# A change to a kernel

A Trainium2 kernel in raw Bass. Each change is traced through the code before it is run; then its result is given, and at the end why.

## The inputs

From the reference program:

~~~python
kernel_name = 'mk_sandwich_d1_jaxref_r4_263028'
_drawn_inputs = setup_inputs
def setup_inputs(seed: int=0):
    np.random.seed(seed)
    _w = jnp.asarray
    def _L0_attn_setup():
        import jax, jax.numpy as jnp
        import numpy as np
        B, S, DM = (2, 512, 512)
        H, KVH, HD = (16, 4, 128)
        REP = H // KVH
        ROPE_BASE = 10000.0
        EPS = 1e-06
        def _rope_tables(seq_len, dim):
            inv_freq = 1.0 / ROPE_BASE ** (jnp.arange(0, dim, 2, dtype=jnp.float32) / dim)
            t = jnp.arange(seq_len, dtype=jnp.float32)
            freqs = jnp.outer(t, inv_freq)
            emb = jnp.concatenate([freqs, freqs], -1)
            return (jnp.cos(emb), jnp.sin(emb))
        def _rotate_half(x):
            d = x.shape[-1] // 2
            return jnp.concatenate([-x[..., d:], x[..., :d]], axis=-1)
        key = jax.random.key(seed)
        k0, k1, k2, k3, k4 = jax.random.split(key, 5)
        w = lambda k, o, i: jax.random.normal(k, (o, i), jnp.float32) * (1.0 / np.sqrt(i))
        return {'x': jax.random.normal(k0, (B, S, DM), jnp.float32), 'Wq': w(k1, H * HD, DM), 'Wk': w(k2, KVH * HD, DM), 'Wv': w(k3, KVH * HD, DM), 'Wo': w(k4, DM, H * HD)}
    _L0_attn_in = _L0_attn_setup()
    def _L0_ffn_setup():
        import jax, jax.numpy as jnp
        import numpy as np
        def _sparsify_2to4(h):
            B, S, I = h.shape
            g = h.reshape(B, S, I // 4, 4)
            a = jnp.abs(g)
            _, idx = jax.lax.top_k(a, 2)
            pos = jnp.arange(4)
            mask = (pos == idx[..., 0:1]) | (pos == idx[..., 1:2])
            return (g * mask.astype(g.dtype)).reshape(B, S, I)
        key = jax.random.key(seed)
        k1, k2, k3, k4 = jax.random.split(key, 4)
        B, S, H, I = (4, 512, 512, 2048)
        x = jax.random.normal(k1, (B, S, H), dtype=jnp.float32)
        w_gate = jax.random.normal(k2, (H, I), dtype=jnp.float32) / np.sqrt(H)
        w_up = jax.random.normal(k3, (H, I), dtype=jnp.float32) / np.sqrt(H)
        w_down = jax.random.normal(k4, (I, H), dtype=jnp.float32) / np.sqrt(I)
        return {'x': x, 'w_gate': w_gate, 'w_up': w_up, 'w_down': w_down}
    _L0_ffn_in = _L0_ffn_setup()
    _d = {'L0_attn_x': _L0_attn_in['x'], 'L0_attn_Wq': _L0_attn_in['Wq'], 'L0_attn_Wk': _L0_attn_in['Wk'], 'L0_attn_Wv': _L0_attn_in['Wv'], 'L0_attn_Wo': _L0_attn_in['Wo'], 'L0_ffn_w_gate': _L0_ffn_in['w_gate'], 'L0_ffn_w_up': _L0_ffn_in['w_up'], 'L0_ffn_w_down': _L0_ffn_in['w_down']}
    _x0 = _d['L0_attn_x']
    _d['L0_attn_x'] = jax.random.normal(jax.random.fold_in(jax.random.key(seed), 1), (2, 1024, 512), dtype=_x0.dtype)
    del _x0
    return _d
def setup_inputs(seed=0):
    import zlib
    import numpy as np
    out = dict(_drawn_inputs(seed))
    spreads = {}
    factors = {}
    for name, (base, spread) in spreads.items():
        noise = np.random.default_rng([zlib.crc32(name.encode()), seed]).standard_normal(out[name].shape)
        drawn = base * np.exp(spread * noise) if base else spread * noise
        out[name] = jnp.asarray(drawn.astype(out[name].dtype))
    for name, factor in factors.items():
        out[name] = (out[name] * factor).astype(out[name].dtype)
    return out
~~~

## The kernel

This version passes the check below. Parts that the changes do not touch are left out, as marked.

~~~python
import math
from contextlib import ExitStack
import numpy as np
import concourse.bass as bass
from concourse import mybir
ALU = mybir.AluOpType
ACT = mybir.ActivationFunctionType
F32 = mybir.dt.float32
F32R = mybir.dt.float32r
BF16 = mybir.dt.bfloat16
P = 128
B, S, DM = 2, 1024, 512
KVH, REP = 4, 4
W = 512
KT = DM // P
TT = S // P
HALF = P // 2
NU = 4
UNITS = B * NU
SLOTS = UNITS * 8
# ... lines 21 to 27 left out
RING_W, RING_R = 4, 3
RING = 5
EDGE = 8 * NU
# ... lines 31 to 35 left out
    return s if s <= 64 else 66
def tick_f(n):
# ... lines 38 to 50 stand in the diff
    return (n - EDGE) // 4, n % 4
def unit_free(v):
    k, j = v // 7, v % 7
# ... lines 54 to 60 stand in the diff
    half, a = sum_place(r)
# ... lines 62 to 69 stand in the diff
    b, c = i // TT, i % TT
    return 31 + c if b else c - 1 if c > 1 else -1
# ... lines 72 to 75 left out
def row_loads(p):
    return sum(from_rows(i) for i in range(p + 1))
JOBS = [(kind, b, t) for kind, b in (("in", 0), ("in", 1), ("res", 0), ("mid", 0), ("res", 1), ("mid", 1),
                                     ("out", 0), ("out", 1)) for t in range(TT)]
TURNS = [j for j in JOBS if j[0] in ("in", "mid")]
# ... lines 81 to 104 left out
LATER = JOBS[TT:-TT]
# ... lines 106 to 110 left out
def weight_plan():
# ... lines 112 to 139 left out
                if j == 0 and u:
                    plan += down
# ... lines 142 to 152 stand in the diff
    return 4 * v + (2 * i + h if i else 1 - h)
class Gate:
# ... lines 155 to 157 left out
    def wait_ge(self, semaphore, count):
        if count > self.passed.get(id(semaphore), 0):
            self.passed[id(semaphore)] = count
            self.engine.wait_ge(semaphore, count)
def build(nc, x, wq, wk, wv, wo, wg, wu, wd, cos_t, sin_t, causal, eye, x1, v_rest, s_keep, w_keep, out):
    with ExitStack() as ctx:
# ... lines 164 to 170 left out
        def sem(name):
            return ctx.enter_context(nc.semaphore(name))
# ... lines 173 to 184 left out
        stage = sb("stage", [P, RING_W, W])
# ... lines 186 to 227 left out
        def pair_landed(gate, j):
            if j >= BY_DVE:
                gate.wait_ge(ld_xq, 64 * (j - BY_DVE + 1))
        def query_lows(gate, j):
            gate.wait_ge(dve_fl, 1)
            gate.wait_ge(pool_fl, j)
# ... lines 234 to 244 left out
        B11, B21, B12, B22, T1, T3, T2, T4 = [(Xh[:, a, c:c + 2, :], Xl[:, a, c:c + 2, :]) for a in (2, 3, 0, 1)
                                              for c in (0, 2)]
        raw_t1, raw_t3 = part[:, 0, 0:2, :], part[:, 0, 2:4, :]
        raw_t2, raw_t4 = stage[:, 0:2, :], stage[:, 2:4, :]
# ... lines 249 to 254 left out
        def hid1(u, i, h):
            if i > 1:
                return stage[:, 2 * (i - 2) + h, :]
# ... lines 258 to 268 left out
        def down_raw(u, i):
            return raw_odd[i][:, :] if u % 2 else raw_even[:, i, :]
        def bank(name):
            return ctx.enter_context(nc.psum_tensor(name, [P, W], F32))
        psS, psY, psSt = [bank(name) for name in ("bank_s", "bank_y", "bank_st")]
        psOD = ctx.enter_context(nc.psum_tensor("bank_od", [P, 2, W], F32))
        psO, psD = psOD[:, 0, :], psOD[:, 1, :]
        psQ = ctx.enter_context(nc.psum_tensor("bank_q", [P, 2, W], F32))
# ... lines 277 to 283 stand in the diff
                return (psY[:, :], psO)[i]
            return psT[:, :] if v_slot(i) % 2 else psQ[:, 1, :]
# ... lines 286 to 296 stand in the diff
            else:
                gate.wait_ge(dve_hl, 2 * d + i - 1)
# ... lines 299 to 301 left out
        def turn_bank(k):
            if k < TT:
                return [psS, psO, psD, psY, psS, psY, psSt, psT][k]
            return psT if k < 3 * TT else psX[k % 2]
# ... lines 306 to 310 left out
        ld_w = [sem(f"ld_w{i}") for i in range(RING_W)]
# ... lines 312 to 315 left out
        st_end = sem("st_end")
# ... lines 317 to 323 stand in the diff
        pool_rs = sem("pool_rs")
# ... lines 325 to 330 left out
        dve_xl = sem("dve_xl")
# ... lines 332 to 345 left out
        dve_den, dve_share, dve_al, dve_y = [sem(n) for n in ("dve_den", "dve_share", "dve_al", "dve_y")]
# ... lines 347 to 351 left out
        dve_s1, dve_ss, act_ss, pool_ss = [sem(n) for n in ("dve_s1", "dve_ss", "act_ss", "pool_ss")]
        dve_t, act_t, pool_t = sem("dve_t"), sem("act_t"), sem("pool_t")
        ld_r = [sem(f"ld_r{i}") for i in range(RING)]
        st_k = [sem(f"st_k{i}") for i in range(8)]
        ld_d = [sem(f"ld_d{i}") for i in range(4)]
        act_d, pool_d = sem("act_d"), sem("pool_d")
        pe_gx, pe_ux = sem("pe_gx"), sem("pe_ux")
        act_n, act_s, act_aa = sem("act_n"), sem("act_s"), sem("act_aa")
        dve_cg, dve_cu, dve_hx = sem("dve_cg"), sem("dve_cu"), sem("dve_hx")
# ... lines 361 to 363 left out
        dve_yf = sem("dve_yf")
# ... lines 365 to 372 left out
        def rows_wait(gate, job):
            if job[0] == "in" and job[1] == 0:
                gate.wait_ge(ld_in[job[2]], 16)
            elif job in ENDING:
                gate.wait_ge(ld_end[job[2]], 16)
            else:
                i = ROWS.index(job)
# ... lines 380 to 386 stand in the diff
            kind, u, i = piece
            if kind == "v":
                return Xh[:, 3 - 2 * u, i, :], Xl[:, 3 - 2 * u, i, :]
            if kind == "d":
                return down_weight(u, i)
            if kind == "o":
                return Oh[:, i, :], Ol[:, i, :]
            i = {"q": i, "k": 4, "g": i, "u": 4 + i}[kind]
            return Wh[i], Wl[i]
        def sums_kept(gate, half):
            for buffer in ((0, 1) if half == 3 else (2, 3)):
                gate.wait_ge(st_s[buffer], 32 * sum(sum_buffer(r) == buffer for r in range(ROUNDS)))
        def hid1_free(gate, u, i, h):
            if i < 2 and u == NU + 1:
                gate.wait_ge(pool_hl, 2 * EDGE // 4)
                gate.wait_ge(dve_hl, 2 * EDGE // 4)
            elif i < 2 and u > NU + 1:
                gate.wait_ge(pool_hl, 4 * (u - 2) + 2 * h + i + 1)
            elif i < 2:
                gate.wait_ge(pe_u, EDGE)
                gate.wait_ge(st_k[5 if i else 7], 32 * NU)
            elif u == NU:
                gate.wait_ge(pool_t, 4)
            else:
                gate.wait_ge(dve_hl, 4 * (u - 1) + 2 * h + i - 1)
        @block.sync
        def _(sp):
            g = Gate(sp)
            def load_piece(k):
                kind, u, i = PLAN[k][0]
                src = {"q": wq, "o": wo, "g": wg, "u": wu, "d": wd}
# ... lines 418 to 424 stand in the diff
                i = ROWS.index(job)
                if i >= RING_R:
                    old = ROWS[i - RING_R]
                    if old in TURNS:
                        g.wait_ge(pe_xt, TURNS.index(old) + 1)
# ... lines 430 to 435 left out
                sp.dma_start(xr[:, i % RING_R, :], src[b, t * P:(t + 1) * P, :]).then_inc(ld_row[i % RING_R], 16)
            def stores(job):
                i = ROWS.index(job)
                return 16 * sum(j in ADDS for j in ROWS[i % RING_R:i + 1:RING_R])
            def load_last(t):
# ... lines 441 to 444 left out
                sp.dma_start(rows_of(("out", 1, t)), x1[1, t * P:(t + 1) * P, :]).then_inc(ld_end[t], 16)
            def load_sums(r):
# ... lines 447 to 451 left out
                to = sum_raw(r).rearrange("p j (i c) -> p j i c", i=2)
                for i in range(2):
                    sp.dma_start(to[:, :, i, :], (wu if up else wg)[k // 2, 2 * (k % 2) + i].rearrange(
                        "p (j c) -> p j c", j=2)).then_inc(ld_s[buffer], 16)
            def store_sums(r):
                g.wait_ge(pool_ss, r + 1)
                for n, of in enumerate(sum_split(r)):
                    sp.dma_start(s_keep[r, n].rearrange("j p w -> p j w"), of.bitcast(F32)).then_inc(st_s[sum_buffer(r)], 16)
            def load_unit(v):
# ... lines 461 to 464 left out
                else:
                    side, count = unit_free(v - RING)
                    g.wait_ge(pe_ux if side == "u" else pe_gx, count)
# ... lines 468 to 471 left out
                for n, to in enumerate((w_hi, w_lo)):
                    of = s_keep[2 * k + j % 2, n, j // 4] if 1 < j < 6 else w_keep[k, min(j, 2), n]
                    sp.dma_start(to[:, i, :].bitcast(F32), of).then_inc(ld_r[i], 16)
# ... lines 475 to 481 stand in the diff
                    else:
                        to = w_keep[2 * u + i // 2, 1 if up else 0, n]
                    sp.dma_start(to, of.bitcast(F32)).then_inc(st_k[4 * up + i], 16)
            def load_down(u, i):
                g.wait_ge(pe_d, 8 * u if (u, i) == (NU, 3) else 8 * (u - 1))
                if i == 3 and u == NU + 1:
                    g.wait_ge(pe_u, EDGE)
                    g.wait_ge(st_k[6], 32 * NU)
                sp.dma_start(down_raw(u, i), wd[u % NU, i]).then_inc(ld_d[i], 16)
            def store_last(t):
                if t < TT - 4:
                    g.wait_ge(pool_add, ADDS.index(("out", 1, t)) + 1)
                else:
                    g.wait_ge(dve_out, CLOSING.index(t) + 1)
                sp.dma_start(out[1, t * P:(t + 1) * P, :], rows_of(("out", 1, t))).then_inc(st_end, 16)
            def store_rows(job):
# ... lines 498 to 500 left out
                to = x1 if kind == "res" else out
                sp.dma_start(to[b, t * P:(t + 1) * P, :], xr[:, i % RING_R, :]).then_inc(st_row[i % RING_R], 16)
            def pair_rows(j):
                _, part, _, whole = pair_of(j)
# ... lines 505 to 508 left out
                for h in range(2):
                    for a in range(2):
                        sp.dma_start(whole[a * HALF:(a + 1) * HALF, h, :],
                                     part[h * HALF:(h + 1) * HALF, a, :]).then_inc(ld_xq, 16)
            def store_values(i):
                g.wait_ge(act_v, i + 1)
                sp.dma_start(v_rest[i // TT, i % TT, :, :], fresh[i % 2][:, P:W]).then_inc(st_v[i % 2], 16)
            def load_values(p, part):
# ... lines 517 to 523 left out
                sp.dma_start(Vr[:, 2 * part:2 * part + 2, 0:P], rows).then_inc(ld_v[part], 16)
            def tables(a):
                half = slice(a * W, (a + 1) * W)
                sp.dma_start(cosb[:, a, :], cos_t[:, half]).then_inc(tab_ld[a], 16)
                sp.dma_start(sinb[:, a, :], sin_t[:, half]).then_inc(tab_ld[a], 16)
            def rows_in(t):
                sp.dma_start(Y[:, t, :], x[0, t * P:(t + 1) * P, :]).then_inc(ld_in[t], 16)
            rows_in(0)
            rows_in(1)
            sp.dma_start(ident[:, :], eye).then_inc(ident_ld, 16)
# ... lines 534 to 544 left out
            sp.dma_start(mask[:, :], causal).then_inc(mask_ld, 16)
# ... lines 546 to 621 left out
            for i in range(RING_R):
                g.wait_ge(st_row[i], 16 * sum(j in ADDS for j in ROWS[i::RING_R]))
            g.wait_ge(st_end, 16 * TT)
        @block.tensor
        def _(pe):
# ... lines 627 to 637 left out
            def project_first():
# ... lines 639 to 641 left out
                g.wait_ge(act_wh, 2)
# ... lines 643 to 647 left out
                for i in range(2):
# ... lines 649 to 655 left out
                    g.wait_ge(dve_xl, 4)
# ... lines 657 to 660 left out
            def turn(job):
                k = TURNS.index(job)
# ... lines 663 to 667 left out
                if k < TT:
                    g.wait_ge(dve_xl, k - 3)
# ... lines 670 to 676 stand in the diff
                for kk in range(KT):
                    ins = pe.transpose(ps[:, kk * P:(kk + 1) * P], xn[:, kk * P:(kk + 1) * P], ident[:, :])
                ins.then_inc(pe_xt, 1)
            def keys(p):
                split_wait(g, ("k", p // 2, 0))
                g.wait_ge(dve_xl, 4 * (p // 8 * 2 + p % 2 + 1))
# ... lines 683 to 687 left out
                g.wait_ge(dve_xl, turned[0])
                project(psT[:, :], 4, p // 8 * 2 + p % 2).then_inc(pe_k, 1)
            def values(i):
                b, c, s = i // TT, i % TT, v_slot(i)
                half, t = 2 * b + c // 4, slice(c % 4 * P, c % 4 * P + P)
                g.wait_ge(dve_xl, 4 * (half + 1))
                if s >= 0 and s % 2 == 0:
                    g.wait_ge(dve_q, 3 * ((s + 4) // 2 + 1))
                elif s >= 0:
                    g.wait_ge(act_v, made[0])
                    g.wait_ge(dve_xl, turned[0])
# ... lines 699 to 711 left out
            def turn_keys(p):
                g.wait_ge(dve_kf, p + 1)
                g.wait_ge(dve_xl, turned[0])
# ... lines 715 to 719 left out
            def queries(i):
                u, p, j = i // 8, i // 4, i // 2
                split_wait(g, ("q", u, i % 4))
                g.wait_ge(dve_xl, 4 * (p // 8 * 2 + p % 2 + 1))
# ... lines 724 to 728 left out
            def output(m):
                if 0 <= m < SLOTS:
                    g.wait_ge(dve_al, m + 1)
                    g.wait_ge(dve_y, m)
# ... lines 733 to 743 left out
            def gate(n):
                u, p = n // 8, n // 4
                half = p // 8 * 2 + p % 2
                g.wait_ge(dve_xl, 4 * TT // 2 + 4 * (half + 1))
# ... lines 748 to 795 left out
            def products_5(k):
# ... lines 797 to 799 left out
                product(gX, v + 4, 1, T1, False).then_inc(pe_gx, 1)
                unit_wait(v + 5)
                g.wait_ge(act_n, 6 * k + 4)
                product(uX, v + 5, 1, T1, False).then_inc(pe_ux, 1)
            def products_34(k):
                v = 7 * k
                g.wait_ge(act_n, 6 * k + 5)
                product(gX, v + 4, 0, B22, False).then_inc(pe_gx, 1)
# ... lines 808 to 810 left out
                product(gY, v + 6, 0, T4, False).then_inc(pe_gx, 1)
                g.wait_ge(act_n, 6 * k + 6)
                product(uX, v + 5, 0, B22, False).then_inc(pe_ux, 1)
                g.wait_ge(dve_cu, 3 * k + 2)
                product(uY, v + 6, 1, T4, False).then_inc(pe_ux, 1)
            def slot_a(s):
# ... lines 817 to 868 left out
                elif s == FREE:
                    gate(0)
# ... lines 871 to 881 left out
                        turned[0] += 1
# ... lines 883 to 902 stand in the diff
                    if second_half(y // 8):
# ... lines 904 to 910 left out
            def slot_f(n):
                tick = tick_f(n)
                if n < EDGE:
                    u, p, j = n // 8, n // 4, n % 4
                    half = p // 8 * 2 + p % 2
                    if n > 0:
                        gate(n)
# ... lines 918 to 923 left out
                elif n < SLOTS:
                    k, beat = quad_of(n)
                    (products_12, products_67, products_5, products_34)[beat](k)
                for job in at(tick, lambda j: turn_tick(*j), TURNS):
# ... lines 928 to 960 left out
        def _(act):
# ... lines 962 to 975 left out
            def split(k):
                kind, u, i = PLAN[k][0]
                g.wait_ge(ld_w[k % RING_W], 16 * (k // RING_W + 1))
                if kind == "q":
                    g.wait_ge(pe_q, 8 * u - 4 + i + 1 if u else 0)
                elif kind == "k":
                    g.wait_ge(pe_k, 2 * u)
                elif kind == "v":
                    g.wait_ge(pe_q, 32 * u)
                elif kind == "o":
                    g.wait_ge(pe_y, 4 * 8 * u - 3 + i if u else 0)
                elif kind == "d":
                    g.wait_ge(pe_d, 8 * u - (0 if i == 3 else 8))
                    g.wait_ge(pe_y, 4 * SLOTS)
                elif u > 0:
                    g.wait_ge(pe_g if kind == "g" else pe_u, 8 * u - 4 + i + 1)
                    g.wait_ge(st_k[4 * (kind == "u") + i], 32 * u)
                elif kind == "g":
                    g.wait_ge(pe_q, SLOTS - 3 + i)
                elif i == 0:
                    g.wait_ge(pe_k, STEPS)
                elif i == 1:
                    g.wait_ge(st_v[0], 16 * TT)
                    g.wait_ge(st_v[1], 16 * TT)
                else:
                    g.wait_ge((pe_s, pe_pv)[i - 2], SLOTS)
                copy(dest(PLAN[k][0])[0], stage[:, k % RING_W, :]).then_inc(act_wh, 1)
# ... lines 1003 to 1022 left out
            def query_terms(j):
                _, part, grown, whole = pair_of(j)
# ... lines 1025 to 1041 left out
            def slot_a(s):
# ... lines 1043 to 1051 left out
                if 0 <= m < SLOTS:
                    u, ms = m // 8, m % 8
                    if ms < 7:
                        g.wait_ge(pe_pv, m + 1)
                        g.wait_ge(pe_st, 7 * u + ms + 1)
                        copy(St[:, :], psSt[:, 0:VP]).then_inc(act_st, 1)
# ... lines 1058 to 1069 left out
                if 0 <= m < SLOTS:
                    g.wait_ge(pe_at, m + 1)
                    g.wait_ge(pe_y, 4 * m)
                    copy(Ah[:, :, :].rearrange("p h t -> p (h t)"), psS[:, :]).then_inc(act_ah, 1)
                if s % 4 == 3:
                    for job in at(tick, lambda j: turn_tick(*j), [j for j in TURNS if j in LATER]):
# ... lines 1076 to 1082 left out
                for k in pieces_at(tick, "qkvgud"):
                    split(k)
# ... lines 1085 to 1090 left out
            def cast_t(n):
                to, of, count = ((T1, raw_t1, 5), (T3, raw_t3, 6), (T2, raw_t2, 8), (T4, raw_t4, 10))[n]
                g.wait_ge(dve_t, count)
                g.wait_ge(pe_u, EDGE if n > 1 else EDGE - 4)
                copy(to[0], of).then_inc(act_t, 1)
            def split_down(u, i):
                g.wait_ge(ld_d[i], 16 * (u - NU + 1))
                copy(down_weight(u, i)[0], down_raw(u, i)).then_inc(act_d, 1)
            def silu(k, i):
                if i == 2:
                    g.wait_ge(pe_gx, 6 * k + 5)
                    g.wait_ge(dve_hx, 4 * k + 1)
                    act.activation(gates[0], gX, ACT.Silu).then_inc(act_s, 1)
# ... lines 1104 to 1106 left out
            def keep_sums(k, i):
# ... lines 1108 to 1113 left out
                copy(gates[(0, 2, 1)[i]], gX).then_inc(act_n, 1)
                hid1_free(g, u, row, h)
                g.wait_ge(pe_ux, 6 * k + (1, 3, 4)[i])
                copy(hid1(u, row, h), uX).then_inc(act_n, 1)
# ... lines 1118 to 1130 left out
            def slot_f(n):
                tick = tick_f(n)
# ... lines 1133 to 1139 stand in the diff
                    g.wait_ge(dve_h, n)
                    g.wait_ge(dve_rank, (n - 1) // 4)
# ... lines 1142 to 1152 left out
                if n % 4 == 0 and 4 <= n <= EDGE:
                    d = n // 4 - 1
                    for i in range(4):
# ... lines 1156 to 1162 stand in the diff
                        split_sums(r)
                if n in (30, 31):
                    cast_t(n - 30)
                if EDGE <= n < SLOTS:
# ... lines 1167 to 1180 left out
                    if beat == 2:
# ... lines 1182 to 1187 left out
                        elif v:
# ... lines 1189 to 1243 left out
        def _(dve):
# ... lines 1245 to 1247 left out
            def variance(job):
                kind, b, t = job
                q = JOBS.index(job)
                if kind == "res":
                    g.wait_ge(dve_y, 32 * b + 24 + t + 1)
                elif kind == "out":
                    g.wait_ge(dve_yf, 32 * b + 24 + t + 1)
# ... lines 1255 to 1263 left out
            def normalise(job):
# ... lines 1265 to 1267 left out
                dve.tensor_scalar(source(job), source(job), mv[q % 4][:, 0:1], rstd[q % 4],
                                  ALU.subtract, ALU.mult).then_inc(dve_nm, 1)
            def split_x(job):
                k = TURNS.index(job)
# ... lines 1272 to 1274 left out
                    sums_kept(g, half)
# ... lines 1276 to 1285 stand in the diff
                g.wait_ge(tab_ld[a], 32)
# ... lines 1287 to 1289 left out
                elif j > 1:
# ... lines 1291 to 1297 left out
            def rotate_sum(j):
                _, part, turned, _ = pair_of(j)
                g.wait_ge(dve_q, 3 * (j + 1))
                dve.scalar_tensor_tensor(part, part, 1.0, turned, ALU.add, ALU.add).then_inc(dve_x, 1)
            def query_sum(j):
                _, part, grown, whole = pair_of(j)
                g.wait_ge(act_qe, j + 1)
                if j < BY_DVE:
                    for h in range(2):
                        for a in range(2):
                            of, to = slice(h * HALF, (h + 1) * HALF), slice(a * HALF, (a + 1) * HALF)
                            ins = dve.scalar_tensor_tensor(whole[to, h, :], grown[of, a, :], 1.0, part[of, a, :],
# ... lines 1310 to 1329 left out
            def slot_a(s):
                tick = tick_a(s)
                m, m2 = s - 1, s - 2
                before = at(tick - 1, lambda j: turn_tick(*j), [j for j in TURNS if j in LATER])
# ... lines 1334 to 1362 left out
                if 0 <= m2 < SLOTS:
                    b, kv, t = m2 // 32, m2 // 8 % 4, m2 % 8
                    g.wait_ge(pe_y, 4 * (m2 + 1))
                    if kv == 0:
# ... lines 1367 to 1370 left out
                        dve.tensor_copy(Y[:, t, :], psY[:, :]).then_inc(dve_y, 1)
                    else:
                        dve.tensor_tensor(Y[:, t, :], psY[:, :], Y[:, t, :], ALU.add).then_inc(dve_y, 1)
                if 0 <= m < SLOTS:
                    g.wait_ge(act_ah, m + 1)
                    g.wait_ge(pe_y, 4 * m)
                    dve.tensor_tensor(Al[:, :, :].rearrange("p h t -> p (h t)"), psS[:, :],
                                      Ah[:, :, :].rearrange("p h t -> p (h t)").bitcast(F32),
                                      ALU.subtract).then_inc(dve_al, 1)
# ... lines 1380 to 1393 left out
            def keep_two(d):
                own = 11 * d
                g.wait_ge(dve_self, own + 2)
                dve.tensor_tensor(pw, ab[:, 0, :], Wmax[1], ALU.is_ge).then_inc(dve_self, 1)
                dve.tensor_tensor(qw, ab[:, 2, :], Wmax[0], ALU.is_gt).then_inc(dve_rank, 1)
                g.wait_ge(dve_self, own + 3)
                g.wait_ge(dve_rank, d + 1)
                dve.tensor_tensor(rr, qw, pw, ALU.subtract).then_inc(dve_self, 1)
                dve.tensor_tensor(pw, pw, qw, ALU.subtract).then_inc(dve_self, 1)
                g.wait_ge(dve_self, own + 5)
                dve.tensor_tensor(m0, c01, rr, ALU.is_gt).then_inc(dve_self, 1)
                dve.tensor_tensor(m2, c23, pw, ALU.is_gt).then_inc(dve_self, 1)
                dve.tensor_scalar(rr, rr, -1.0, 1.0, ALU.mult, ALU.add).then_inc(dve_self, 1)
                dve.tensor_scalar(pw, pw, -1.0, 1.0, ALU.mult, ALU.add).then_inc(dve_self, 1)
                g.wait_ge(dve_self, own + 6)
                dve.tensor_tensor(hid[:, 0, :], hid[:, 0, :], m0, ALU.mult).then_inc(dve_hs, 1)
                g.wait_ge(dve_self, own + 8)
                dve.tensor_tensor(c01, c01, rr, ALU.is_lt).then_inc(dve_self, 1)
                g.wait_ge(dve_self, own + 9)
                dve.tensor_tensor(c23, c23, pw, ALU.is_lt).then_inc(dve_self, 1)
                g.wait_ge(dve_self, own + 10)
                dve.tensor_tensor(hid[:, 1, :], hid[:, 1, :], c01, ALU.mult).then_inc(dve_hs, 1)
# ... lines 1416 to 1421 stand in the diff
                                      ALU.subtract).then_inc(dve_hl, 1)
            def sum_weights(r):
# ... lines 1424 to 1427 left out
                dve.tensor_tensor(three, two, three, ALU.subtract)
                g.wait_ge(dve_s1, 2 * r + 1)
                dve.tensor_tensor(two, one, two, ALU.subtract).then_inc(dve_s1, 1)
                g.wait_ge(dve_s1, 2 * r + 2)
                dve.tensor_tensor(four, four, two, ALU.subtract).then_inc(dve_ss, 1)
            def combine_x(step):
# ... lines 1434 to 1436 left out
                if step == 0:
# ... lines 1438 to 1445 stand in the diff
                                        (raw_t1, raw_t1, low[b12], ALU.add), (raw_t3, raw_t3, low[b22], ALU.add),
                                        (raw_t1, raw_t1, low[b11], ALU.subtract),
                                        (raw_t3, raw_t3, low[b12], ALU.subtract),
                                        (raw_t2, high[b22], raw_t1, ALU.subtract), (raw_t2, raw_t2, low[b22], ALU.add),
                                        (raw_t4, high[b21], raw_t2, ALU.subtract),
                                        (raw_t4, raw_t4, low[b21], ALU.add))[step]
                dve.tensor_tensor(to, first, other, op).then_inc(dve_t, 1)
# ... lines 1453 to 1458 left out
            def keep_masks(v, h):
# ... lines 1460 to 1465 left out
                dve.tensor_tensor(rrs, qws, pws, ALU.subtract).then_inc(dve_kt, 1)
                dve.tensor_tensor(pws, pws, qws, ALU.subtract).then_inc(dve_kt, 1)
# ... lines 1468 to 1480 left out
            def hidden_lows(v, h):
                d = 2 * (NU + v) + h
                for i in range(2, 4):
                    g.wait_ge(act_hh, 4 * d + i + 1)
                    dve.tensor_tensor(hidden(d)[1][:, i, :], hid1(NU + v, i, h), hidden(d)[0][:, i, :].bitcast(F32),
                                      ALU.subtract).then_inc(dve_hl, 1)
            def gate_sum(k, i):
                to = gates[i]
                g.wait_ge(act_n, 6 * k + (1, 5, 3)[i])
                g.wait_ge(pe_gx, 6 * k + (2, 4, 6)[i])
                dve.tensor_tensor(to, to, gY, ALU.add).then_inc(dve_cg, 1)
            def up_sum(k, i):
                to = hid1(NU + k // 2, 2 * (k % 2) + (i > 0), i % 2)
                g.wait_ge(act_n, 6 * k + (2, 6, 4)[i])
                g.wait_ge(pe_ux, 6 * k + (2, 4, 6)[i])
                dve.tensor_tensor(to, to, uY, ALU.add).then_inc(dve_cu, 1)
            def gated(k, i):
                u, row = NU + k // 2, 2 * (k % 2)
                g.wait_ge(act_s, 4 * k + i + 1)
                if i == 2:
                    hid1_free(g, u, row, 1)
                    g.wait_ge(pe_ux, 6 * k + 5)
                    dve.tensor_tensor(hid1(u, row, 1), uX, gates[0], ALU.mult).then_inc(dve_hx, 1)
                else:
                    to = hid1(u, row + (i > 0), i % 2 if i < 2 else 0)
                    g.wait_ge(dve_cu, 3 * k + (1, 2, 0, 3)[i])
                    dve.tensor_tensor(to, to, gates[(0, 1, 0, 2)[i]], ALU.mult).then_inc(dve_hx, 1)
            def add_down(y):
                b, t, first = y // 32, y % 8, y // 8 % 4 == 0
                g.wait_ge(pe_d, y + 1)
                if first:
                    g.wait_ge(pool_add, 8 + 8 * b + t + 1)
                    dve.tensor_copy(Y[:, t, :], down_bank(y)).then_inc(dve_yf, 1)
                else:
                    dve.tensor_tensor(Y[:, t, :], down_bank(y), Y[:, t, :], ALU.add).then_inc(dve_yf, 1)
# ... lines 1516 to 1519 left out
            def slot_f(n):
                tick = tick_f(n)
                downs = [y for y in range(SLOTS) if add_beat(y) == n]
# ... lines 1523 to 1530 left out
                for job in at(tick - 1, lambda j: turn_tick(*j), TURNS):
# ... lines 1532 to 1534 left out
                if n % 4 == 0 and 4 <= n <= EDGE:
                    pair(1, c23, n).then_inc(dve_self, 1)
# ... lines 1537 to 1546 stand in the diff
                    k, beat = quad_of(n)
                    v, late = k // 2, k % 2
                    if beat == 0:
                        if v and not late:
                            pair_1(v - 1, 1, 0)
                        elif v:
# ... lines 1553 to 1555 left out
                        for y in downs:
                            add_down(y)
# ... lines 1558 to 1561 left out
                    if beat == 1:
                        gated(k, 0)
                        for y in downs:
                            add_down(y)
# ... lines 1566 to 1572 left out
                    if beat == 2:
                        gate_sum(k, 1)
                        for y in downs:
                            add_down(y)
# ... lines 1577 to 1579 left out
                    if beat == 3:
                        gated(k, 1)
                        for y in downs:
                            add_down(y)
# ... lines 1584 to 1587 left out
                        up_sum(k, 2)
                if n == SLOTS:
# ... lines 1590 to 1598 stand in the diff
                    keep_masks(NU - 1, 1)
                if n == SLOTS + 2:
                    keep_rows(NU - 1, 1)
                    hidden_lows(NU - 1, 1)
                if n > SLOTS:
                    for y in downs:
# ... lines 1605 to 1613 stand in the diff
                for step in {28: (0, 1), 29: (2, 3, 4), 30: (5, 6), 31: (7,)}.get(n, ()):
                    combine_x(step)
                for job in at(tick, lambda j: add_tick(j) - 1, ENDING[-1:]):
                    q, sums_of = JOBS.index(job), Y[:, job[2], :]
                    g.wait_ge(dve_var, q + 1)
                    dve.tensor_scalar(sums_of, sums_of, mv[q % 4][:, 0:1], None, ALU.subtract).then_inc(dve_nm, 1)
# ... lines 1620 to 1658 left out
            dve.tensor_tensor(big_l[:, 0, 0:2, :], pair_of(0)[3], big_h[:, 0, 0:2, :].bitcast(F32),
                              ALU.subtract).then_inc(dve_fl, 1)
            query_sum(1)
            g.wait_ge(act_kh, 1)
            dve.tensor_tensor(Kl[:, :], xk, Kh[:, :].bitcast(F32), ALU.subtract).then_inc(dve_kl, 1)
# ... lines 1664 to 1671 left out
        def _(pool):
            g = Gate(pool)
            def lo(dst, full, hi):
# ... lines 1675 to 1679 left out
            def split(k):
                hi_to, lo_to = dest(PLAN[k][0])
                g.wait_ge(act_wh, k + 1)
                lo(lo_to, stage[:, k % RING_W, :], hi_to).then_inc(pool_wl, 1)
# ... lines 1684 to 1695 left out
            def key_low(p):
                g.wait_ge(act_kh, p + 1)
                lo(Kl[:, :], xk, Kh[:, :]).then_inc(pool_kl, 1)
            def query_low(j):
                heads = slice(2 * (j % 2), 2 * (j % 2) + 2)
                g.wait_ge(act_qh, j + 1)
                lo(big_l[:, j // 2 % 2, heads, :], pair_of(j)[3], big_h[:, j // 2 % 2, heads, :]).then_inc(pool_fl, 1)
            def slot_a(s):
                tick = tick_a(s)
                for k in pieces_at(tick, "o"):
                    split(k)
# ... lines 1707 to 1713 left out
                for k in pieces_at(tick, "qkvgu"):
                    split(k)
                for job in at(tick, add_tick, ADDS):
                    add(job)
            def sum_low(r):
# ... lines 1719 to 1725 stand in the diff
            def split_down(u, i):
                hi, low = down_weight(u, i)
                g.wait_ge(act_d, 4 * (u - NU) + i + 1)
                lo(low, down_raw(u, i), hi).then_inc(pool_d, 1)
            def hidden_lows(d):
                for i in range(2):
                    g.wait_ge(act_hh, 4 * d + i + 1)
                    lo(hidden(d)[1][:, i, :], hid1(d // 2, i, d % 2), hidden(d)[0][:, i, :]).then_inc(pool_hl, 1)
# ... lines 1734 to 1740 stand in the diff
                if n == EDGE:
                    t_low(2)
                if n % 4 == 0 and 4 <= n <= EDGE:
                    d = n // 4 - 1
# ... lines 1745 to 1751 stand in the diff
                        sum_low(r)
# ... lines 1753 to 1765 left out
                for u in DOWN_AT:
                    for i in range(4):
                        if DOWN_AT[u][i] == n:
# ... lines 1769 to 1836 left out
~~~

## The check

Each version is built for the chip and then run in the instruction-level simulator with its race detector on. The run must end, and the outputs must be finite and agree with the reference within bounds. A version can fail by a data race, a semaphore race, a deadlock, NaN or inf, wrong values, a read of memory that it has not written, or a refusal by the build. The simulator fills memory that was never written with NaN and refuses most reads of bytes that still belong to an earlier tile.

## Change 1, to the kernel above

~~~diff
--- before.py
+++ after.py
@@ -38,13 +38,19 @@
     return 65 if n == 0 else 66 + n
 def down_beat(y):
     if y < EDGE:
-        return y + 6
+        return y + 6 if y < EDGE - 3 else (36, 38, 40)[y - EDGE + 3]
     if y >= LAST:
         return y + 9
-    return SLOTS if y > 50 else 8 * (y // 8) + 11 + min(y % 8, 6)
+    return SLOTS if y > 49 else 8 * (y // 8) + 11 + min(y % 8, 6)
 def add_beat(y):
     n = down_beat(y)
     return n if n >= SLOTS or n < EDGE else n + 1
+def down_place(y):
+    if y < EDGE:
+        return y % 3
+    return y % 4 if y < SLOTS - 4 else 4 + y % 4
+def same_place(y):
+    return max([i for i in range(y) if down_place(i) == down_place(y)], default=-1)
 def downs_at(n):
     return [y for y in range(SLOTS) if down_beat(y) == n]
 def quad_of(n):
@@ -54,7 +60,7 @@
     return ("g", "u", "g", "u", "g", "u", "u")[j], 6 * k + (2, 2, 4, 4, 5, 5, 6)[j]
 def turns_of(v):
     return v // RING + 1
-SUM_AT = [1, 2, 3, 5, 6, 7, 9, 10, 11, 13, 14, 15, 17, 18, 19, 20]
+SUM_AT = [1, 2, 2, 3, 5, 6, 6, 7, 9, 10, 10, 11, 13, 14, 14, 15]
 def sum_place(r):
     return 2 + r // 2 % 2, r % 2
 def sum_buffer(r):
@@ -62,8 +68,8 @@
     return 2 * (3 - half) + a
 def sum_uses(r):
     return sum(sum_buffer(i) == sum_buffer(r) for i in range(r))
-DOWN_LD = {NU: (33, 33, 33, 39), NU + 1: (39, 39, 39, 39), NU + 2: (51, 51, 51, 51), NU + 3: (59, 59, 59, 59)}
-DOWN_AT = {NU: (35, 36, 37, 41), NU + 1: (42, 43, 44, 45), NU + 2: (52, 53, 54, 55), NU + 3: (60, 61, 62, 63)}
+DOWN_LD = {NU: (33, 33, 33, 41), NU + 1: (41, 41, 41, 41), NU + 2: (51, 51, 51, 51), NU + 3: (59, 59, 59, 59)}
+DOWN_AT = {NU: (35, 36, 37, 42), NU + 1: (43, 44, 45, 46), NU + 2: (52, 53, 54, 55), NU + 3: (60, 61, 62, 63)}
 def k_slot(p):
     return 4 * p - 4
 def v_slot(i):
@@ -142,11 +148,8 @@
     return plan[:OPEN] + [(piece, max(when, 0)) for piece, when in plan[OPEN:]]
 PLAN = weight_plan()
 PIECE = {piece: k for k, (piece, _) in enumerate(PLAN)}
-def by_dve(piece):
+def last_down(piece):
     return piece[0] == "d" and piece[2] == 3
-def split_count(k):
-    kind = by_dve(PLAN[k][0])
-    return sum(by_dve(piece) == kind for piece, _ in PLAN[:k + 1])
 def pieces_at(tick, kinds):
     return [k for k, (piece, when) in enumerate(PLAN) if when == tick and piece[0] in kinds]
 def pair_number(v, i, h):
@@ -277,7 +280,7 @@
         psT = bank("bank_t")
         psG = [psQ[:, 0, :], psS[:, :]]
         psU = [psQ[:, 1, :], psT[:, :]]
-        psX = [psY, psSt]
+        psX = [psSt, psSt]
         gX, uX, gY, uY = psQ[:, 0, :], psQ[:, 1, :], psT[:, :], psSt[:, :]
         def value_bank(i):
             if i < 2:
@@ -286,11 +289,7 @@
         def turned_keys_bank(p):
             return psT if p else psSt
         def down_bank(y):
-            if y < EDGE:
-                return (psO, psD)[y % 2]
-            if y < SLOTS - 4:
-                return (psO, psD, psY[:, :], psS[:, :])[y % 4]
-            return (gX, uX, gY, uY)[y % 4]
+            return (psO, psD, psY[:, :], psS[:, :], gX, uX, gY, uY)[down_place(y)]
         def low_landed(gate, d, i):
             if i < 2:
                 gate.wait_ge(pool_hl, 2 * d + i + 1)
@@ -317,7 +316,6 @@
         ld_xq = sem("ld_xq")
         act_wh = sem("act_wh")
         pool_wl = sem("pool_wl")
-        dve_wl = sem("dve_wl")
         dve_bn = sem("dve_bn")
         dve_var = sem("dve_var")
         dve_agg = sem("dve_agg")
@@ -380,7 +378,7 @@
                 gate.wait_ge(ld_row[i % RING_R], 16 * (i // RING_R + 1))
         def split_wait(gate, piece):
             k = PIECE[piece]
-            gate.wait_ge(dve_wl if by_dve(piece) else pool_wl, split_count(k))
+            gate.wait_ge(pool_wl, k + 1)
         def halves(kind, b, t):
             return 2 * b + t // 4
         def dest(piece):
@@ -418,7 +416,7 @@
                 src = wk[u % NU] if kind == "k" else wv[i] if kind == "v" else src[kind][u % NU, i]
                 if k >= RING_W:
                     before = k - RING_W
-                    g.wait_ge(dve_wl if by_dve(PLAN[before][0]) else pool_wl, split_count(before))
+                    g.wait_ge(pool_wl, before + 1)
                 sp.dma_start(stage[:, k % RING_W, :], src).then_inc(ld_w[k % RING_W], 16)
             def load_rows(job):
                 kind, b, t = job
@@ -475,7 +473,7 @@
             def store_piece(k):
                 kind, u, i = PLAN[k][0]
                 up = kind == "u"
-                g.wait_ge(pool_wl, split_count(k))
+                g.wait_ge(pool_wl, k + 1)
                 for n, of in enumerate(dest(PLAN[k][0])):
                     if i % 2:
                         to, of = w_keep[2 * u + i // 2, 2, n][:, HALVES[up]], of[:, HALVES[1]]
@@ -670,7 +668,7 @@
                 elif k < 3 * TT:
                     g.wait_ge(dve_xl, k)
                 else:
-                    g.wait_ge(dve_xl, k - 1)
+                    g.wait_ge(dve_xl, k)
                     g.wait_ge(dve_y, SLOTS)
                     g.wait_ge(act_st, 7 * UNITS)
                 xn = rows_of(job)
@@ -883,20 +881,17 @@
             def down(y):
                 d, ts = y // 4, y % 4
                 g.wait_ge(act_a, 4 * SLOTS)
-                if y < EDGE + 2:
-                    g.wait_ge(dve_yf, y - 1)
-                elif y < EDGE + 4:
-                    g.wait_ge(dve_xl, len(TURNS))
+                g.wait_ge(dve_y, SLOTS)
+                g.wait_ge(dve_yf, same_place(y) + 1)
+                if down_place(y) == 3:
                     g.wait_ge(act_sg, EDGE)
-                elif y < SLOTS - 4:
-                    g.wait_ge(dve_yf, y - 3)
-                elif y == SLOTS - 4:
+                if y == SLOTS - 4:
                     g.wait_ge(act_s, 4 * QUADS - 1)
                 elif y == SLOTS - 3:
                     g.wait_ge(dve_hx, 4 * QUADS - 1)
                 elif y == SLOTS - 2:
                     g.wait_ge(dve_cg, 3 * QUADS)
-                else:
+                elif y == SLOTS - 1:
                     g.wait_ge(dve_cu, 3 * QUADS)
                 for i in range(4):
                     low_landed(g, d, i)
@@ -1133,7 +1128,7 @@
                 for job in at(tick - 1, lambda j: turn_tick(*j), TURNS):
                     split_x(job)
                 for k in pieces_at(tick, "d"):
-                    if not by_dve(PLAN[k][0]):
+                    if not last_down(PLAN[k][0]):
                         split(k)
                 if 1 <= n <= EDGE:
                     i = (n - 1) % 4
@@ -1156,7 +1151,7 @@
                         g.wait_ge(dve_hs, 4 * d + i + 1)
                         copy(hidden(d)[0][:, i, :], hid[:, i, :]).then_inc(act_hh, 1)
                 for k in pieces_at(tick, "gud"):
-                    if PLAN[k][0][0] != "d" or by_dve(PLAN[k][0]):
+                    if PLAN[k][0][0] != "d" or last_down(PLAN[k][0]):
                         split(k)
                 for r in range(ROUNDS):
                     if SUM_AT[r] + 1 == n:
@@ -1276,10 +1271,6 @@
                 dve.tensor_tensor(Xl[:, half, :, t * P:(t + 1) * P],
                                   turn_bank(k)[:, :].rearrange("p (c t) -> p c t", c=KT),
                                   Xh[:, half, :, t * P:(t + 1) * P].bitcast(F32), ALU.subtract).then_inc(dve_xl, 1)
-            def split(k):
-                hi, lo = dest(PLAN[k][0])
-                g.wait_ge(act_wh, k + 1)
-                dve.tensor_tensor(lo, stage[:, k % RING_W, :], hi.bitcast(F32), ALU.subtract).then_inc(dve_wl, 1)
             def rotate(j):
                 banks, part, turned, _ = pair_of(j)
                 a = j // 2 % 2
@@ -1416,6 +1407,7 @@
                 dve.tensor_tensor(hid[:, 2, :], hid[:, 2, :], m2, ALU.mult).then_inc(dve_hs, 1)
                 g.wait_ge(dve_self, own + 11)
                 dve.tensor_tensor(hid[:, 3, :], hid[:, 3, :], c23, ALU.mult).then_inc(dve_hs, 1)
+            def first_lows(d):
                 for i in range(2, 4):
                     g.wait_ge(act_hh, 4 * d + i + 1)
                     dve.tensor_tensor(hidden(d)[1][:, i, :], hid[:, i, :], hidden(d)[0][:, i, :].bitcast(F32),
@@ -1438,8 +1430,7 @@
                     g.wait_ge(dve_xl, len(TURNS))
                     g.wait_ge(pe_u, EDGE - 4)
                 if step == 6:
-                    g.wait_ge(pool_wl, split_count(max(k for k in range(len(PLAN)) if not by_dve(PLAN[k][0]))))
-                    g.wait_ge(dve_wl, NU)
+                    g.wait_ge(pool_wl, len(PLAN))
                 g.wait_ge(dve_t, (0, 0, 1, 2, 3, 4, 5, 7, 8, 9)[step])
                 to, first, other, op = ((raw_t1, high[b12], high[b11], ALU.subtract),
                                         (raw_t3, high[b22], high[b12], ALU.subtract),
@@ -1537,10 +1528,15 @@
                     if n == EDGE:
                         gate_sum(0, 0)
                         up_sum(0, 0)
-                    keep_two(n // 4 - 1)
                 if n < EDGE:
                     for y in downs:
                         add_down(y)
+                if n % 4 == 0 and 4 <= n <= EDGE:
+                    keep_two(n // 4 - 1)
+                if n == EDGE:
+                    first_lows(n // 4 - 1)
+                if n % 4 == 1 and 4 < n < EDGE:
+                    first_lows(n // 4 - 1)
                 if EDGE < n <= SLOTS and n % 4 == 0:
                     gated((n - EDGE) // 4 - 1, 3)
                 if EDGE <= n < SLOTS:
@@ -1590,9 +1586,10 @@
                     pair_1(NU - 1, 1, 0)
                     add_down(downs[0])
                     keep_masks(NU - 1, 0)
+                    add_down(downs[1])
                     keep_rows(NU - 1, 0)
                     hidden_lows(NU - 1, 0)
-                    for y in downs[1:]:
+                    for y in downs[2:]:
                         add_down(y)
                 if n == SLOTS + 1:
                     pair_1(NU - 1, 1, 1)
@@ -1605,9 +1602,6 @@
                         add_down(y)
                 for job in stats:
                     variance(job)
-                for k in pieces_at(tick, "d"):
-                    if by_dve(PLAN[k][0]):
-                        split(k)
                 for r in range(ROUNDS):
                     if SUM_AT[r] == n:
                         sum_weights(r)
@@ -1719,7 +1713,7 @@
                 g.wait_ge(act_ss, r + 1)
                 lo(sum_split(r)[1], sum_raw(r), sum_split(r)[0]).then_inc(pool_ss, 1)
             def t_low(n):
-                to, of, count = ((T1, raw_t1, 7), (T3, raw_t3, 6), (T2, raw_t2, 9), (T4, raw_t4, 10))[n]
+                to, of, count = ((T1, raw_t1, 7), (T3, raw_t3, 6), (T2, raw_t2, 8), (T4, raw_t4, 10))[n]
                 g.wait_ge(act_t, n + 1)
                 g.wait_ge(dve_t, count)
                 lo(to[1], of, to[0]).then_inc(pool_t, 1)
@@ -1734,7 +1728,7 @@
             def slot_f(n):
                 tick = tick_f(n)
                 for k in pieces_at(tick, "d"):
-                    if not by_dve(PLAN[k][0]):
+                    if not last_down(PLAN[k][0]):
                         split(k)
                 for job in at(tick, norm_tick, LATER):
                     scaling(job)
@@ -1745,7 +1739,9 @@
                     for i in range(2):
                         g.wait_ge(act_hh, 4 * d + i + 1)
                         lo(hidden(d)[1][:, i, :], hid[:, i, :], hidden(d)[0][:, i, :]).then_inc(pool_hl, 1)
-                for k in pieces_at(tick, "gu"):
+                for k in pieces_at(tick, "gud"):
+                    if not last_down(PLAN[k][0]) and PLAN[k][0][0] == "d":
+                        continue
                     split(k)
                 for r in range(ROUNDS):
                     if SUM_AT[r] + 1 == n:
~~~

### Trace

1. The hunks, in order.
- `down_beat`, `down_place`, `same_place`: y=29,30,31 move to beats 36,38,40, and y=50 moves to SLOTS. Banks become y%3, then y%4, then 4+y%4.
- `SUM_AT`: rounds come earlier, two in some slots (buffers in Xh/Xl halves 2 and 3, `ld_s`, `st_s`).
- `DOWN_LD`, `DOWN_AT`: 39 becomes 41, and the splits move one slot.
- `by_dve`, `split_count`, `dve_wl` go. `pool_wl` now counts every piece (`split_wait`, `load_piece`, `store_piece`, `combine_x`).
- `psX` becomes psSt twice, and the turn wait rises from `k - 1` to `k`.
- `down`: waits on `dve_y`, `dve_yf`, `act_sg`.
- Act: rename only.
- DVE: `split` goes, `first_lows` leaves `keep_two`, adds move ahead of `keep_two`, and add 50 joins add 51 ahead of `keep_rows`.
- Pool: T2 low waits 8 instead of 9, and Pool takes the last down splits.

2. Down banks by hand. y=0,1,2 take psO, psD, psY with `same_place` -1, so `dve_yf` 0. y=3 returns to psO and waits 1, which is the add of y=0. y=29 (place 2) follows 26 and waits 27. y=30 waits 28, y=31 waits 29. Across the change of rule, y=32 (place 0) follows 30 and waits 31; y=33 follows 31 and waits 32; y=34 follows 29 and waits 30; y=35 is psS, with no earlier down. Each count is exactly the add that empties the bank, provided adds run in order of y.

3. Do adds run in order of y? Add beats: y=25 at 31, 26 at 33, 27 at 34, 28 at 35, 29 at 37, 30 at 39, 31 at 41, 32 at 44. No beat falls on 32. Slots 33, 35, 37, 39, 41 and 44 are beats 1,3,1,3,1,0 and each printed block holds `for y in downs: add_down(y)`. The order stands.

4. Earlier owners of those banks. psY was written by `output` and read by DVE for `dve_y`; `g.wait_ge(dve_y, SLOTS)` now precedes every down. psS held gates; `if down_place(y) == 3: g.wait_ge(act_sg, EDGE)` covers its first down, y=35. gX, uX, gY, uY for y=60..63 keep their four waits, the final `else` being rewritten as `elif y == SLOTS - 1`. Could a turn still share psY with a down, a bank collision as the Trainium skill warns? `psX = [psSt, psSt]` takes every turn from k=24 off psY, so none can.

5. psSt now serves turns 24..31 alone. Turn k waits `dve_xl` k, so the Xl subtraction of turn k-1 has finished; that subtraction reads Xh's result and so follows Act's copy. Turn 24 keeps `act_st` 7*UNITS. uY writes psSt from slot 32, by which time `combine_x` has waited `dve_xl` len(TURNS). Deadlock by two turns in one slot? DVE splits a turn in the following slot, so the second of two turns at one tick would have to wait for that slot's split. `turn_tick` is left out. Eight turns have the slots up to 28, and nothing printed pairs them.

6. Pool's count. `pool_wl >= k + 1` names piece k only if Pool follows PLAN order. Pool in slot_f does non-last d first, then g, u and last d, the same two groups in which Act raises `act_wh`. Pool waits `act_wh` k+1 under the same numbering, so Pool's order equals Act's, on which the cumulative count already rested. In `slot_a` Pool has no d, but split of d waits `pe_y` 4*SLOTS and belongs to slot_f.

7. `combine_x` step 6 at slot 30 waits `pool_wl` len(PLAN). The last d (u=3, i=3) waits `pe_d` 24, y=23 at beat 29. Could its tick be 31? The old DVE waited `dve_wl` NU at the same spot on its own splits, issued ahead of it, so the tick is at most 30. Act's slot 30 needs `dve_h` 30, and Pool's splits need Act's casts; the splits of neither need step 6, since `cast_t` and `t_low` follow them. No cycle appears. With all pieces read by Pool, stage is free for raw_t2.

8. T2 low. Steps increment `dve_t` one each; step 6 makes it 7 and step 7, the last write of raw_t2, makes it 8. Step 8 only reads raw_t2. A wait of 8 therefore covers every write, as `cast_t` already uses. Lowering from 9 loses nothing.

9. `first_lows`. d=0 runs at slot 5, a middle d=3 at 17, d=6 at 29, d=7 at slot 32; none twice, none missed. `dve_hl` still rises 2 per d in order. PE's y=0 at slot 6 waits `dve_hl` 1 and 2, issued at slot 5; y=28 at 34 follows slot 32. Is hid rewritten first? Slot n handles row (n-1)%4, so slot 5 touches row 0, while rows 2 and 3 come at 7 and 8. `keep_two` after the adds: `add_down` raises only `dve_yf`, so the `dve_self` count from own is undisturbed.

10. Slot SLOTS: downs are 50..55. PE places 2,3,0,1,2,3; y=54 waits `dve_yf` 51, y=55 waits 52. DVE adds 50, makes masks, adds 51, then makes rows and lows of d=14. If d=14 shares storage with d=12 (y=48..51), those downs are already added, hence complete, before `keep_rows`. Downs 50 and 51 do not need d=14, so no circle forms. y=56 waits 53.

11. Down weights. `load_down(NU, 3)` waits `pe_d` 32; y=31 now issues at 40, the load at 41, the split at 42, y=32 at 43. The units of NU+1 also wait `pe_d` 32 at 41, after slot 40. The tables were shifted along with the beats. The SP slot order is left out.

12. `SUM_AT`. Reuse of a buffer, r to r+4: 1 to 5, 2 to 6, 2 to 6, 3 to 7, later 11 to 15. The gap falls from at least 5 to 4. Two rounds in a slot (r=1 and 2) use buffers of (2,1) and (3,0), distinct. `pool_ss` r+1, `act_ss` r+1 and `dve_s1` 2r keep order. Memory is held by `st_s` counts; whether SP places a load ahead of the store it waits for depends on unprinted lines. Ending at 15 rather than 20 only eases `sums_kept`.

13. `variance` for ("out",0,7) waits `dve_yf` 32, now raised at slot 41 rather than 38. A fixed statistics tick before 41 would stall DVE on itself; the tick formula is left out.

14. Weighing: every printed bank, count and order closes. What remains are three unseen schedules (turn ticks, SP's sum order, statistics ticks), each a possible deadlock and none shown. The riskiest new access is down into psY among three rotating banks, closed by `g.wait_ge(dve_yf, same_place(y) + 1)` with `dve_y` SLOTS. The forecast is a pass, with deadlock as the main alternative.

Verdict before the run: it passes the check (chance of passing: 77 in 100).

### Result

The version failed with a semaphore race.

~~~text
SemaphoreRace: Activation (I-9400) waits for semaphore $220 ld_d3 >= 16, which can be met by SP (I-1036) (incremented it to 16) and also by SP (I-1041) (incremented it to 32): on hardware the wait may pass after either.
~~~

## Trying a fix

The wait is Activation's, in `split_down(NU, 3)`: `ld_d[3]` at least 16. SP's I-1036 is `load_down(NU, 3)`; its I-1041 is `load_down(NU + 1, 3)`, which raises the count to 32. `DOWN_LD` puts both in slot 41, and `DOWN_AT` puts the split in slot 42. Both loads pass `pe_d` 32; `pe_u` EDGE and `st_k[6]` say nothing of the first load or of Activation's wait. So the second increment is ordered after neither. The moved `DOWN_LD` and `DOWN_AT` rows set it off; the pair shared slot 39 before, and what hid this there likely rests on left-out order. A repair must order each increment after its predecessor. A wait in `load_down` supplies that for every buffer, without making SP wait for a later split.

~~~diff
--- before.py
+++ after.py
@@ -483,4 +483,6 @@
             def load_down(u, i):
                 g.wait_ge(pe_d, 8 * u if (u, i) == (NU, 3) else 8 * (u - 1))
+                if u > NU:
+                    g.wait_ge(ld_d[i], 16 * (u - NU))
                 if i == 3 and u == NU + 1:
                     g.wait_ge(pe_u, EDGE)
~~~

For `load_down(NU + 1, 3)` the new wait is 16, so the increment to 32 follows the one Activation counts; later units wait 32 and 48 likewise. Each awaited load was issued earlier by SP and depends on nothing after it, so no circle forms, and the next increment follows the wait in SP's own order. The remaining risk is another race or deadlock that this message hid, chiefly in the left-out turn and statistics schedules. Chance of passing: 72 in 100.

The patched version passed the check.

The run confirms that the reported race is gone and that no other fault showed; the patched version was not run on a chip. The patch cures the fault, but with more waits than the message asks for: twelve loads get one, and only that of `load_down(NU + 1, 3)` was reported. It gives up the overlap of that load with its predecessor. "`DOWN_LD` and `DOWN_AT` rows set it off" is a guess at left-out order. "A repair must order each increment after its predecessor" is too strict: an increment ordered after the wait for its predecessor would be safe as well. That SP issues each awaited load earlier rests on `DOWN_LD` and on the left-out slot loop.

## Why change 1 failed

The rule that decides the case, by the settled reading of a wait for at least a count: an uncounted increment is safe when it is ordered after the wait, or after the increments that the wait counted. The Trainium skill's DMA page gives the reason: the increments of two DMAs in flight on one semaphore mix.

On a chip Act could cast stale `raw_even` bytes, although the two raw buffers differ; not run.

The printed lines do not show what ordered the pair or hid the race before the change; the SP slot loop is left out.

The trace in hindsight. Step 11 went wrong. It noted that the units of NU + 1 "also wait `pe_d` 32 at 41", beside the load of (NU, 3), and then relied on "The tables were shifted along with the beats". The shift is not uniform: for (NU, 3) the load moves two slots and the split one, so the load now stands one slot ahead of its split instead of two. Whether that narrower gap brought the race out is not shown. The semaphore `ld_d[i]` was never followed, and step 1 did not list it under `DOWN_LD`.

Printed code sufficed to raise the suspicion: `.then_inc(ld_d[i], 16)` is indexed by i alone, and nothing printed in `load_down` of the failing version makes the later load wait for the earlier one or for its split.

Step 14 said that "every printed bank, count and order closes", which the order of the two increments of `ld_d[3]` does not. It therefore misjudged the remaining risks as three possible deadlocks; none of them is the fault reported, and none appeared in the patched version's run.

To carry over. When load slots are moved, list for each DMA semaphore the loads that share it, and check for each wait that every later load it does not count is ordered after that wait or after the completion of the loads it counts; distinct destination buffers do not make a shared count safe.
